# A change to a kernel

A Trainium2 kernel in raw Bass. Each change is traced through the code before it is run; then its result is given, and at the end why.

## The inputs

The reference program's inputs, by name, type and shape:

~~~text
L0_attn_a_hidden_states: float32 [2, 2048, 256]
L0_attn_a_Wq: float32 [256, 256]
L0_attn_a_Wk: float32 [256, 256]
L0_attn_a_Wv: float32 [256, 256]
L0_attn_a_Wc: float32 [256, 256]
L0_attn_a_terrace_mix: float32 [64]
L0_attn_a_index_decays: float32 [16, 64]
L0_attn_a_mega_decays: float32 [16]
L0_attn_b_w_gate: float32 [256, 4]
L0_attn_b_w_q: float32 [256, 128]
L0_attn_b_w_k: float32 [4, 256, 128]
L0_attn_b_w_v: float32 [4, 256, 256]
L0_attn_b_w_gk1: float32 [4, 256, 16]
L0_attn_b_w_gk2: float32 [4, 16, 128]
L0_attn_b_b_gk: float32 [4, 128]
L0_attn_b_w_ks: float32 [256, 128]
L0_attn_b_w_vs: float32 [256, 256]
L0_attn_b_w_gk1s: float32 [256, 16]
L0_attn_b_w_gk2s: float32 [16, 128]
L0_attn_b_b_gks: float32 [128]
L0_attn_b_w_g: float32 [256, 256]
L0_attn_b_w_o: float32 [256, 256]
L0_attn_b_norm_w: float32 [64]
L0_ffn_gate_w: float32 [16, 256]
L0_ffn_w_gate: float32 [16, 256, 128]
L0_ffn_w_up: float32 [16, 256, 128]
L0_ffn_w_down: float32 [16, 128, 256]
L0_ffn_ws_gate: float32 [256, 128]
L0_ffn_ws_up: float32 [256, 128]
L0_ffn_ws_down: float32 [128, 256]
~~~

## The kernel

This version passes the check below. Parts that the changes do not touch are left out, as marked.

~~~python
import numpy as np
import concourse.bass as bass
from concourse import mybir
from contextlib import ExitStack
F32 = mybir.dt.float32
BF16 = mybir.dt.bfloat16
U32 = mybir.dt.uint32
ALU = mybir.AluOpType
ACT = mybir.ActivationFunctionType
AX = mybir.AxisListType
ds = bass.ds
P = 128
B, L, D = 2, 2048, 256
T = B * L
KC = D // P
NT = L // P
LN_EPS = 1e-5
H, DH, SEG = 16, 16, 64
R = L // SEG
HH = H // 2
NOISE_EPS = 1e-5
MASKED = 1.0e30
CW = 512
EV = DH + 1
SCALE = float(DH) ** -0.5
Q_PARTS = ((0, 3), (0, 2), (0, 1))
K_REPS = (3, 2, 1)
SLOTS = 6
class Mem:
# ... lines 30 to 33 left out
    def sb(self, name, shape, dt=F32):
        return self.ctx.enter_context(self.nc.sbuf_tensor(self.tag + name, shape, dt))
    def ps(self, name, shape, dt=F32):
        return self.ctx.enter_context(self.nc.psum_tensor(self.tag + name, shape, dt))
# ... lines 38 to 48 left out
def make_identity(pool, ident, made):
    pool.memset(ident[:, :], 0.0).then_inc(made, 1)
# ... lines 51 to 53 left out
def phase_project(nc, x, wq, wk, wv, q_parts, k_parts, q_full, k_tok, v_tok, terrace_mix, index_decays, mega_decays,
                  tw, eid, decay, stream, sq, sk, kh, vh, vs,
                  ident, identb, mask):
    with ExitStack() as ctx:
        m = Mem(nc, ctx, "pj_")
        G = 4
        W = G * P
# ... lines 61 to 63 left out
        TW = SEG + P
# ... lines 65 to 74 left out
        part = m.sb("part", [P, 2, 4, 3, W], BF16)
# ... lines 76 to 97 left out
        def _(sp):
# ... lines 99 to 108 left out
            for u in range(2):
                sp.dma_start(tmix[u * SEG:(u + 1) * SEG, :], terrace_mix).then_inc(cin, 16)
                sp.dma_start(dec[u * SEG:(u + 1) * SEG, :], index_decays).then_inc(cin, 16)
            sp.dma_start(lam_raw[:, :], mega_decays.to_broadcast([R, H])).then_inc(cin, 16)
            for n in range(NS):
                b, st, u = n // NSB, n % NSB, n % 2
                if n == NSB + 1:
# ... lines 116 to 119 left out
                    for lo, hi in Q_PARTS:
                        for p in range(lo, hi):
                            sp.dma_start(sq[slot * DH:(slot + 1) * DH, 0, :], q_parts[p, 0:DH, :]).then_inc(head_in, 16)
                            slot += 1
                if n == NSB + 2:
                    slot = 0
                    for p, reps in enumerate(K_REPS):
                        for _ in range(reps):
                            sp.dma_start(sk[slot * DH:(slot + 1) * DH, 0, :], k_parts[p, 0:DH, :]).then_inc(head_in, 16)
# ... lines 129 to 131 left out
                    sp.dma_start(vs[0:SEG, 0, EV:NT * EV], v_tok[0, SEG:P, 0:(NT - 1) * EV]).then_inc(head_in, 16)
                    sp.dma_start(vs[SEG:P, 0, :], v_tok[0, 0:SEG, :]).then_inc(head_in, 16)
                for i, j in enumerate(ORDER):
# ... lines 135 to 142 left out
                    sp.dma_start(dst[:, b * D + half:b * D + half + P, st * W:(st + 1) * W].rearrange("s p t -> p s t"),
                                 part[:, u, j, :, :]).then_inc(stored[b][u], 16)
# ... lines 145 to 153 left out
            for j in range(1, P // R):
                sp.dma_start(decay[j * R:(j + 1) * R, :, :], decay[0:R, :, :]).then_inc(spread, 16)
            sp.wait_ge(spread, 16 * (P // R - 1))
# ... lines 157 to 162 left out
        def _(pool):
            pool.memset(eps[:, :], LN_EPS).then_inc(made, 1)
            pool.memset(ident[:, :], 0.0).then_inc(made, 1)
# ... lines 166 to 169 left out
            pool.iota(gap_i[:, :], pattern=[[1, R]], base=-1, channel_multiplier=-1).then_inc(cmade, 1)
# ... lines 171 to 175 left out
            pool.memset(mask32[SEG:P, 0:SEG], MASKED).then_inc(made, 1)
            pool.wait_ge(made, 6)
            pool.tensor_copy(identb[:, :], ident[:, :]).then_inc(made, 1)
# ... lines 179 to 183 left out
            pool.memset(mask[:, 1, 0:SEG], MASKED).then_inc(made, 1)
# ... lines 185 to 187 left out
            for n in range(NS):
                u = n % 2
                for j in range(2):
                    pool.wait_ge(s_c0, 4 * n + j + 3)
                    pool.tensor_tensor(rest[:, u, j, :], full[:, u, j, :], part[:, u, j, 0, :], ALU.subtract).then_inc(g_r, 1)
                for j in range(2):
                    pool.wait_ge(s_c1, 4 * n + j + 3)
                    pool.tensor_tensor(part[:, u, j, 2, :], rest[:, u, j, :], part[:, u, j, 1, :], ALU.subtract).then_inc(g_p2, 1)
            pool.wait_ge(g_p2, 2 * NS)
            pool.wait_ge(cdone, 3 + H)
            pool.affine_select(out=decay[0:R, :, :], in_=decay[0:R, :, :], compare_op=ALU.is_gt, fill=0.0, base=0,
                               pattern=[[0, H], [1, R]], channel_multiplier=-1).then_inc(cut, 1)
        @block.vector
        def _(dve):
# ... lines 202 to 221 left out
            for n in range(NS):
# ... lines 223 to 225 left out
                for i, j in ((0, 2), (1, 3)):
                    dve.wait_ge(s_full, 4 * n + i + 1)
                    nc.vector.tensor_copy(part[:, u, j, 0, :], full[:, u, j, :]).then_inc(s_c0, 1)
# ... lines 229 to 232 left out
                for i, j in ((0, 2), (1, 3)):
                    dve.wait_ge(s_r, 2 * n + i + 1)
                    nc.vector.tensor_copy(part[:, u, j, 1, :], rest[:, u, j, :]).then_inc(s_c1, 1)
                for i, j in ((2, 0), (3, 1)):
                    dve.wait_ge(s_full, 4 * n + i + 1)
                    nc.vector.tensor_copy(part[:, u, j, 0, :], full[:, u, j, :]).then_inc(s_c0, 1)
# ... lines 239 to 244 left out
                for i, j in ((2, 0), (3, 1)):
                    dve.wait_ge(g_r, 2 * n + j + 1)
                    nc.vector.tensor_copy(part[:, u, j, 1, :], rest[:, u, j, :]).then_inc(s_c1, 1)
# ... lines 248 to 255 left out
        def _(act):
            act.wait_ge(made, 1)
            def deviation(n):
                act.wait_ge(s_var, (n + 1) * G)
                nc.scalar.activation(std[:, n, :], mv[:, n, :, 1], ACT.Sqrt, bias=eps[:, 0:1]).then_inc(s_std, 1)
            def normalise(n):
# ... lines 262 to 264 left out
                for t in range(G):
                    ins = nc.scalar.activation(hn[:, t, :], x_s[:, n, t, :], ACT.Identity, bias=nbias[:, n, t:t + 1],
                                               scale=rstd[:, n, t:t + 1])
                ins.then_inc(s_hn, 1)
            def keep_turned(n):
                for k in range(KC):
# ... lines 271 to 273 left out
                    nc.scalar.copy(hT[:, n % 2, k, :], p_T[k][:, :]).then_inc(s_hT, 1)
            def keep_full(n, i):
# ... lines 276 to 280 left out
                nc.scalar.activation(full[:, n % 2, j, :], p_qk[(4 * n + i) % 3][:, :], ACT.Copy,
                                     scale=-SCALE if j < 2 else 1.0).then_inc(s_full, 1)
            def keep_v(n, i):
# ... lines 284 to 287 left out
                nc.scalar.copy(vv[:, b, :, :].rearrange("p h (t e) -> p t h e", e=EV)[:, t0:t0 + 2, :, 0:DH],
                               p_v[:, :, :].rearrange("p t (h e) -> p t h e", h=H)).then_inc(s_vv, 1)
            def keep_k(n, i):
                b, t0 = n // NSB, n % NSB * G + 2 * i
                act.wait_ge(s_kT, 2 * n + i + 1)
                nc.scalar.copy(kk[:, b, :, :].rearrange("p h (t e) -> p t h e", e=DH)[:, t0:t0 + 2, :, :],
                               p_k[i][:, :, :].rearrange("p t (h e) -> p t h e", h=H)).then_inc(s_kk, 1)
# ... lines 295 to 316 left out
            for u in range(2):
                nc.scalar.activation(eid[u * SEG:(u + 1) * SEG, :, u], dec[u * SEG:(u + 1) * SEG, :],
                                     ACT.Exp).then_inc(cdone, 1)
            act.wait_ge(s_lam, 2)
            for h in range(H):
                nc.scalar.activation(decay[0:R, h, :], gap[:, :], ACT.Exp, scale=lam[:, h:h + 1]).then_inc(cdone, 1)
        @block.tensor
        def _(pe):
            pe.wait_ge(made, 3)
            def turn(n):
# ... lines 327 to 329 left out
                for k in range(KC):
                    for t in range(G):
                        ins = nc.tensor.transpose(p_T[k][:, t * P:(t + 1) * P], hn[:, t, k * P:(k + 1) * P], ident[:, :])
# ... lines 333 to 341 left out
            def values(n, i):
                if n or i:
                    pe.wait_ge(s_vv, 2 * n + i)
                for t in range(2):
                    at = (2 * i + t) * P
                    for k in range(KC):
                        ins = nc.tensor.matmul(p_v[:, t, :], hT[:, n % 2, k, at:at + P], wv_s[:, k, :], start=(k == 0),
                                               stop=(k == KC - 1))
                ins.then_inc(s_v, 1)
            def turn_keys(n, i):
# ... lines 352 to 354 left out
                for t in range(2):
                    at = (2 * i + t) * P
                    for half in range(2):
                        ins = nc.tensor.transpose(p_k[i][:, t, half * P:(half + 1) * P],
                                                  full[:, n % 2, 2 + half, at:at + P], ident[:, :])
# ... lines 360 to 362 left out
            for n in range(NS):
# ... lines 364 to 366 left out
                values(n, 0)
                if n + 1 < NS:
                    turn(n + 1)
                values(n, 1)
                turn_keys(n, 0)
                turn_keys(n, 1)
CH = 1024
NQ = 4
KK = 3
QUADS = [(i, 7 - i, 8 + i, NT - 1 - i) for i in range(NQ)]
MISSING = 3.0e38
def phase_attend(nc, q_parts, k_parts, k_tok, v_tok, tw, eid, decay, sq, sk, kh, vh, vs, ident, identb, mask, Y, kv_dram, x, q_full, wc, kvc,
                 q0, x0, wc_s, own, state, keep):
# ... lines 380 to 386 stand in the diff
        NB = CH // P
        NS_B = 3
# ... lines 389 to 395 stand in the diff
            return g // NQ * UH + first[g % NQ] + k
        def unit_end(g):
            return unit(g, 0) + 1 + len(units[g % NQ])
        e_at = [P * t * (t - 1) // 2 for t in range(NT)]
        kvo = m.sb("kvo", [P, NT, KVW])
        E = m.sb("E", [P, P * NT * (NT - 1) // 2 + 4 * P])
        Tt = m.sb("Tt", [P, NQ, NQ, TW])
        TTs = m.sb("TTs", [P, 2, NQ * P])
        mn, rs = m.sb("mn", [P, NQ, NQ, KK]), m.sb("rs", [P, NQ, NQ, KK])
        top, diff = m.sb("top", [P, 2, NQ]), m.sb("diff", [P, 2, NQ, KK])
        f, fr = m.sb("f", [P, NQ, NQ, KK]), m.sb("fr", [P, NQ, KK])
        half = m.sb("half", [P, NQ, P // 2])
        tot, inv = m.sb("tot", [P, 2, NQ]), m.sb("inv", [P, 2, NQ])
        tot2, fi = m.sb("tot2", [P, NQ]), m.sb("fi", [P, NQ, KK])
# ... lines 410 to 416 stand in the diff
        M = m.ps("M", [P, CW])
        s_ready = m.sem("ready")
        qk_in = [m.sem(f"qk_in{u}") for u in range(2)]
        kv_in = [m.sem(f"kv_in{u}") for u in range(2)]
        QK_LOADS, KV_LOADS = 16 * 2 * SLOTS, 16 * 4
        s_S, s_mn, s_E = m.sem("S_written"), m.sem("minima"), m.sem("E_done")
        s_top, s_diff, s_f = m.sem("top"), m.sem("diff"), m.sem("f")
        s_half = m.sem("half_sums")
        s_ds, s_w, s_c2 = m.sem("diag_sums"), m.sem("weights"), m.sem("c2")
        s_tot, s_inv = m.sem("tot"), m.sem("inv")
        s_TT, s_TTs, s_O, s_invt, s_Y = m.sem("TT"), m.sem("TTs"), m.sem("OT"), m.sem("inv_t"), m.sem("Y")
        s_P, s_pc, s_pT, s_pTs = m.sem("pcs_mm"), m.sem("pcs_copy"), m.sem("pcsT_mm"), m.sem("pcsT_copy")
        s_kvo, s_KV, s_kvr, s_K2 = m.sem("kvo"), m.sem("KV"), m.sem("kvr"), m.sem("K2")
        s_own, kvc_in, s_keep = m.sem("own"), m.sem("kvc_in"), m.sem("keep")
        s_den, s_kvn, ahead = m.sem("den"), m.sem("kvn"), m.sem("ahead")
# ... lines 432 to 434 left out
        def _(sp):
            def load_qk(n):
                u, slot = n % 2, 0
                for lo, hi in Q_PARTS:
                    for part in range(lo, hi):
                        sp.dma_start(sq[slot * DH:(slot + 1) * DH, u, :],
                                     q_parts[part, n * DH:(n + 1) * DH, :]).then_inc(qk_in[u], 16)
                        slot += 1
                slot = 0
                for part, reps in enumerate(K_REPS):
                    for _ in range(reps):
                        sp.dma_start(sk[slot * DH:(slot + 1) * DH, u, :],
                                     k_parts[part, n * DH:(n + 1) * DH, :]).then_inc(qk_in[u], 16)
                        slot += 1
            def load_kv(n):
# ... lines 450 to 452 left out
                sp.dma_start(vs[0:SEG, u, EV:NT * EV], v_tok[n, SEG:P, 0:(NT - 1) * EV]).then_inc(kv_in[u], 16)
                sp.dma_start(vs[SEG:P, u, :], v_tok[n, 0:SEG, :]).then_inc(kv_in[u], 16)
            load_qk(1)
            load_kv(1)
            for n in range(NHEAD):
                if n + 2 < NHEAD:
# ... lines 459 to 461 left out
                    sp.wait_ge(s_kvo, n + 1)
                    load_kv(n + 2)
                sp.wait_ge(s_kvn, n + 1)
                sp.dma_start(kv_dram[n, :, :, :].rearrange("d r e -> r d e"),
                             kvn[:, n % 2, :].rearrange("r (d e) -> r d e", d=DH)).then_inc(kv_out[n % 2], 16)
                if n == H + 1:
                    for u in range(2):
                        sp.wait_ge(kv_out[u], 16 * (n // 2 + 1))
                    sp.dma_start(kvc[:, :, :, :], kv_dram[0:H, :, :, :].rearrange("(j h) d r e -> (h d) j r e", j=KC)
                                 ).then_inc(kvc_in, 16)
                    sp.dma_start(q0[:, :, :], q_full[:, 0:4 * P].rearrange("(k p) t -> p k t", k=KC)).then_inc(ahead, 16)
                    sp.dma_start(x0[:, :, :], rows(x, 0, 4)).then_inc(ahead, 16)
                    sp.dma_start(wc_s[:, :, :], wc).then_inc(ahead, 16)
            sp.wait_ge(ahead, 48)
            for u in range(2):
                sp.wait_ge(kv_out[u], 16 * (NHEAD // 2))
# ... lines 478 to 485 stand in the diff
            def differences(g):
                pool.wait_ge(s_top, g + 1)
                pool.tensor_tensor(diff[:, g % 2, :, :], mn[:, g % NQ, :, :],
                                   top[:, g % 2, :].unsqueeze(2).to_broadcast([P, NQ, KK]), ALU.subtract
                                   ).then_inc(s_diff, 1)
            def weights(g):
                q = g % NQ
                pool.wait_ge(s_f, g + 1)
                pool.wait_ge(s_ds, g + 1)
                pool.tensor_tensor(fr[:, :, :], f[:, q, :, :], rs[:, q, :, :], ALU.mult).then_inc(s_w, 1)
# ... lines 496 to 500 left out
                pool.tensor_tensor(fi[:, :, :], f[:, q, :, :], inv[:, g % 2, :].unsqueeze(2).to_broadcast([P, NQ, KK]),
# ... lines 502 to 505 left out
                h = g // NQ % H
                pool.tensor_tensor(c2[:, g % 2, :, :, PAD:PAD + 2],
                                   fi[:, :, :].unsqueeze(3).to_broadcast([P, NQ, KK, 2]),
                                   eid[:, h, :].unsqueeze(1).unsqueeze(1).to_broadcast([P, NQ, KK, 2]),
                                   ALU.mult).then_inc(s_c2, 1)
            def diag_sums(g):
                pool.wait_ge(s_E, unit(g, 0) + 1)
                w = P // 2
                pool.tensor_tensor(half[:, :, 0:w], Tt[:, g % NQ, :, SEG:SEG + w], Tt[:, g % NQ, :, SEG + w:TW], ALU.add
# ... lines 515 to 521 left out
                pool.wait_ge(s_half, step)
                pool.tensor_tensor(rs[:, g % NQ, :, 0], half[:, :, 0], half[:, :, 1], ALU.add).then_inc(s_ds, 1)
            def products(n, t0, t1):
                u = n % 2
                if t0 == 0:
                    if n:
                        pool.wait_ge(kv_in[u], (n // 2 + u) * KV_LOADS)
                    if n:
                        pool.wait_ge(s_KV, n)
# ... lines 531 to 537 stand in the diff
                    ins.then_inc(s_kvo, 1)
            differences(0)
            diag_sums(0)
            for g in range(NG):
                n, q = divmod(g, NQ)
                weights(g)
                if q == 3:
                    products(n, 0, 5)
                elif n and q == 0:
                    products(n - 1, 5, 10)
                elif n and q == 1:
                    products(n - 1, 10, NT)
                if g + 1 < NG:
                    differences(g + 1)
                    diag_sums(g + 1)
            products(NHEAD - 1, 5, NT)
# ... lines 554 to 571 left out
        def _(act):
            act.wait_ge(s_ready, 1)
            def window_exps(g):
                q = g % NQ
                v = unit(g, 0)
                if g >= NQ:
                    act.wait_ge(s_P, g - NQ + 1)
                act.wait_ge(s_mn, v + 1)
                for s in range(NQ):
                    at = s // 2 * CW + s % 2 * TW
                    ins = nc.scalar.activation(Tt[:, q, s, :], S[v % NS_B][:, at:at + TW], ACT.Exp,
                                               bias=mn[:, q, s, 0:1], scale=-1.0)
                ins.then_inc(s_E, 1)
# ... lines 585 to 595 stand in the diff
            def keep_pcs(n):
# ... lines 597 to 603 stand in the diff
                    act.wait_ge(s_KV, n)
                nc.scalar.copy(pcsT[:, :], M[:, :]).then_inc(s_pTs, 1)
            def keep_kvr(n):
# ... lines 607 to 613 stand in the diff
            for g in range(NG):
# ... lines 615 to 620 stand in the diff
                        if k == 1:
                            factors(g)
                        if n and k == 4 and q == 0:
# ... lines 624 to 631 stand in the diff
            keep_kvr(NHEAD - 1)
        @block.vector
        def _(dve):
            nc.vector.tensor_scalar(keep[:, :], tw[:, :], 1.0 / SCALE, -1.0 / SCALE, ALU.mult, ALU.add).then_inc(s_keep, 1)
            dve.wait_ge(s_ready, 1)
            def window_minima(g):
                v = unit(g, 0)
                dve.wait_ge(s_S, v + 1)
                nc.vector.tensor_reduce(
                    mn[:, g % NQ, :, 0].rearrange("p (b s) -> p b s", b=2),
                    S[v % NS_B][:, :].rearrange("p (b c) -> p b c", b=2)[:, :, 0:2 * TW].rearrange(
                        "p b (s c) -> p b s c", s=2), AX.X, ALU.min).then_inc(s_mn, 1)
# ... lines 644 to 652 stand in the diff
                nc.vector.tensor_reduce(top[:, g % 2, :], mn[:, q, :, :], AX.X, ALU.min).then_inc(s_top, 1)
            def inverses(g):
# ... lines 655 to 661 stand in the diff
            def outputs(g):
                n, q = divmod(g, NQ)
                b, h = divmod(n, H)
                o = M[:, 0:NQ * EV].rearrange("p (s e) -> p s e", s=NQ)
                dve.wait_ge(s_O, g + 1)
                nc.vector.reciprocal(inv_t[:, g % 2, :], o[:, :, DH]).then_inc(s_invt, 1)
                dve.wait_ge(s_invt, g + 1)
                for c in range(2):
                    ins = nc.vector.scalar_tensor_tensor(
                        Y[:, b * NT + c * 8 + q:b * NT + c * 8 + 8 - q:7 - 2 * q, h * DH:(h + 1) * DH], o[:, 2 * c:2 * c + 2, 0:DH], tw[:, 0:1],
                        inv_t[:, g % 2, 2 * c:2 * c + 2].unsqueeze(2).to_broadcast([P, 2, DH]), ALU.mult, ALU.mult)
                ins.then_inc(s_Y, 1)
# ... lines 674 to 680 stand in the diff
                if n >= 2:
                    dve.wait_ge(kv_out[u], n // 2 * 16)
                nc.vector.tensor_scalar(kvn[:, u, :], M[0:R, 0:DH * DH], rden[:, 0:1], None, ALU.mult).then_inc(s_kvn, 1)
            window_minima(0)
            for k in range(1, 1 + len(units[0])):
                minima(0, k)
            tops(0)
            for g in range(NG):
                n, q = divmod(g, NQ)
                if g + 1 == NG:
# ... lines 691 to 697 left out
                for k in range(1, 1 + len(units[(g + 1) % NQ])):
# ... lines 699 to 708 left out
            normalise(NHEAD - 1)
        @block.tensor
        def _(pe):
            def window(g):
                n, q = divmod(g, NQ)
                u, v = n % 2, unit(g, 0)
                if q == 0 and n:
                    pe.wait_ge(qk_in[u], (n // 2 + u) * QK_LOADS)
                if v >= NS_B:
                    pe.wait_ge(s_E, v - NS_B + 1)
                for b in range(2):
                    for x in STRIPS:
                        nc.tensor.matmul(S[v % NS_B][x, b * CW:b * CW + 2 * TW], identb[:, x],
                                         mask[:, 1 if q == 0 and b == 0 else 0, :], start=True, stop=True)
                    for s in range(2 * b, 2 * b + 2):
                        t = QUADS[q][s]
                        lo = 0 if t else SEG
                        at = b * CW + s % 2 * TW
                        for x in STRIPS:
                            ins = nc.tensor.matmul(S[v % NS_B][x, at + lo:at + TW],
                                                   sq[:, u, t * P + x.start:t * P + x.stop],
                                                   sk[:, u, t * P - SEG + lo:(t + 1) * P], start=False, stop=True,
                                                   skip_group_check=True)
                ins.then_inc(s_S, 1)
# ... lines 733 to 766 stand in the diff
                u = n % 2
                if q == 0 and n:
                    pe.wait_ge(kv_in[u], (n // 2 + u) * KV_LOADS)
                if g == 0:
                    pe.wait_ge(s_ready, 3)
                pe.wait_ge(s_TTs, g + 1)
                for s, t in enumerate(QUADS[q]):
                    for x in STRIPS:
                        v = vs if x.stop <= SEG else vh
                        ins = nc.tensor.matmul(M[x, s * EV:(s + 1) * EV], TTs[:, g % 2, s * P + x.start:s * P + x.stop],
                                               v[:, u, t * EV:(t + 1) * EV], start=True, stop=True)
                ins.then_inc(s_O, 1)
            touched = set()
            def add_to(j, cols, lhsT, rhs, n):
                ins = nc.tensor.matmul(pcs[j * R:(j + 1) * R, cols[0]:cols[1]].rearrange("p (b c) -> p b c", c=P),
# ... lines 782 to 784 left out
            def sums(g, s, parts):
                n, q = divmod(g, NQ)
                t = QUADS[q][s]
                if s == 0:
                    pe.wait_ge(s_c2, g + 1)
                    if q == 0 and n:
                        pe.wait_ge(s_pc, n)
                ins = None
                if 0 in parts:
                    ins = add_to(t % 4, (t // 4 * P, t // 4 * P + P), c2[:, g % 2, s, 0, PAD - 2 * t:PAD - 2 * t + R],
                                 Tt[:, q, s, SEG:TW].unsqueeze(1), n)
                for j, (c0, w) in enumerate(chunks(t)):
                    if j not in parts:
                        continue
                    for x in range(min(4, w // P)):
                        nb = (w // P - x + 3) // 4
                        at = e_at[t] + c0 + x * P
                        ins = add_to(x, (2 * j * P, (2 * j + nb) * P),
                                     c2[:, g % 2, s, 1 + j, PAD - 2 * t:PAD - 2 * t + R],
                                     E[:, at:at + nb * 4 * P].rearrange("p (b c) -> p b c", c=4 * P)[:, :, 0:P], n)
                if s == NQ - 1 and 1 in parts:
                    ins.then_inc(s_P, 1)
            def turn_pcs(n):
                pe.wait_ge(s_pc, n + 1)
                pe.wait_ge(s_Y, min(n * NQ + NQ + 2, NG))
# ... lines 810 to 831 stand in the diff
            def next_sums(g, s, parts):
                if g >= 1:
                    sums(g - 1, s, parts)
            def next_scores(g, k):
                if g + 1 < NG and k <= len(units[(g + 1) % NQ]):
                    scores(g + 1, k)
            for g in range(NG):
# ... lines 839 to 869 stand in the diff
        m = Mem(nc, ctx, "mg_")
        G = 2
        W = G * P
        NS = T // W
        SS = W // SEG
        LW = 2 * W
        ident = m.sb("ident", [P, P])
        kvc1 = m.sb("kvc1", [P, KC, R, DH])
        qs, x_s = m.sb("qT", [P, KC, T - LW]), m.sb("x", [P, (T - LW) // P, D])
# ... lines 879 to 885 left out
        varied, half, rstd, shift, nbias = (m.sb(k, [P, NR]) for k in ("varied", "half", "rstd", "shift", "nbias"))
# ... lines 887 to 891 left out
        def queries(n, k, t, s):
            at = n * W + t * P + s * SEG
            return q0[:, k, at:at + SEG] if at < LW else qs[:, k, at - LW:at - LW + SEG]
# ... lines 895 to 897 left out
        def _(sp):
            for c in range(1, NS // 2):
                at = slice((c - 1) * LW, c * LW)
# ... lines 901 to 903 left out
                if c == 1:
                    sp.dma_start(kvc1[:, :, :, :], kv_dram[H:2 * H, :, :, :].rearrange("(j h) d r e -> (h d) j r e", j=KC)
                                 ).then_inc(kv_in, 16)
        @block.gpsimd
        def _(pool):
            pool.memset(ident[:, :], 0.0).then_inc(made, 1)
            pool.wait_ge(made, 1)
            pool.affine_select(out=ident[:, :], in_=ident[:, :], compare_op=ALU.not_equal, fill=1.0, base=0,
# ... lines 912 to 938 left out
        def _(act):
            for n in range(NS):
# ... lines 941 to 943 left out
                nc.scalar.copy(yT[:, n % 2, :, :], p_T[n % 2][:, :, :]).then_inc(s_yT, 1)
                if n >= 7 and n % 2 and (n - 7) // 2 < K:
                    k = (n - 7) // 2
                    act.wait_ge(s_rstd, 4 * (k + 1))
                    for a in range(k * 4, (k + 1) * 4):
                        nc.scalar.activation(hx[:, a, 0:D], Y[:, a, :], ACT.Identity, bias=nbias[:, a:a + 1],
                                             scale=rstd[:, a:a + 1]).then_inc(s_hn, 1)
# ... lines 951 to 1037 left out
def phase_moe(nc, acc, tw, gate, w_gu, w_down, xs, yb, memory_rows, x_out, tag, hx, K):
    with ExitStack() as ctx:
# ... lines 1040 to 1042 left out
        W = G * P
# ... lines 1044 to 1051 left out
        ident = m.sb("ident", [P, P])
# ... lines 1053 to 1065 left out
        varied, half = m.sb("varied", [P, NTT]), m.sb("half", [P, NTT])
# ... lines 1067 to 1080 left out
        before, step_at = m.sb("before", [P, NE]), m.sb("step_at", [P, NE])
# ... lines 1082 to 1213 left out
        def _(act):
            def front(n):
                act.wait_ge(s_rstd, 4 * (1 + sum(n >= z for _, z in SETS)))
                for t in range(G):
                    nc.scalar.activation(hx[:, n * G + t, 0:D], acc[:, n * G + t, :], ACT.Identity,
                                         bias=nbias[:, n * G + t:n * G + t + 1],
                                         scale=rstd[:, n * G + t:n * G + t + 1]).then_inc(s_hn, 1)
# ... lines 1221 to 1225 left out
            for n in range(NS):
                u = n % 2
                for k in range(KC):
# ... lines 1229 to 1231 left out
                    nc.scalar.copy(hT[:, u, k, :], p_T[k][:, :]).then_inc(s_hT, 1)
# ... lines 1233 to 1237 left out
                nc.scalar.activation(ex[:, :, :], p_l[:, 0:G * NE].rearrange("p (g e) -> p g e", g=G), ACT.Exp,
                                     scale=-1.0).then_inc(s_ex, 1)
# ... lines 1240 to 1246 left out
            for t in range(NTILE + 1):
                if t < NTILE:
# ... lines 1249 to 1251 left out
                    nc.scalar.copy(xT[:, t % 2, :, :].rearrange("p k t -> p (k t)"), p_T[t % 2][:, 0:D]).then_inc(s_xTs, 1)
# ... lines 1253 to 1261 left out
        def _(dve):
# ... lines 1263 to 1284 left out
            for n in range(NS):
# ... lines 1286 to 1330 left out
                nc.vector.tensor_reduce(slot_f[:, :, :], mine[:, :, :, :], AX.X, ALU.add).then_inc(s_chain, 1)
# ... lines 1332 to 1353 left out
            nc.vector.tensor_reduce(pe_j[:, :], before[:, :], AX.X, ALU.add).then_inc(s_spread, 1)
            nc.vector.tensor_tensor(step_at[:, :], step_at[:, :], before[:, :], ALU.mult).then_inc(s_spread, 1)
            dve.wait_ge(s_spread, 3)
            nc.vector.tensor_reduce(row_j[:, :], step_at[:, :], AX.X, ALU.add).then_inc(s_spread, 1)
            nc.vector.tensor_scalar(spread[:, 0, :], ident[:, :], pe_j[:, 0:1], None, ALU.mult).then_inc(s_spread, 1)
# ... lines 1359 to 1362 left out
            nc.vector.tensor_scalar(spread[:, 1, :], ident[:, :], row_j[:, 0:1], None, ALU.mult).then_inc(s_spread, 1)
# ... lines 1364 to 1404 left out
        def _(pe):
# ... lines 1406 to 1500 left out
            def turn_h(t):
# ... lines 1502 to 1504 left out
                nc.tensor.transpose(bank[2 + t % 2][:, 0:P], hd[:, t % 2, :], ident[:, :]).then_inc(s_hT2, 1)
# ... lines 1506 to 1528 left out
GH, GK, GV = 4, 32, 64
# ... lines 1530 to 1532 left out
def phase_route(nc, acc, tw_f, yb, w_gate, gx, hT_dram, tw_dram, weights, w_gk1t, w_gk2, w12):
    with ExitStack() as ctx:
# ... lines 1535 to 1537 left out
        W = G * P
# ... lines 1539 to 1541 left out
        ident = m.sb("ident", [P, P])
# ... lines 1543 to 1546 left out
        half = m.sb("half", [P, NTT])
# ... lines 1548 to 1659 left out
        def _(act):
            act.wait_ge(made, 14)
            def front(n):
                t0 = first_tile(n)
                act.wait_ge(s_rstd, 4 * (1 + sum(n >= z for _, z in SETS)))
                for t in range(G):
                    at = n * G + t
                    nc.scalar.activation(hx[:, t0 + t, 0:D], acc[:, t0 + t, :], ACT.Identity,
                                         bias=nbias[:, at:at + 1], scale=rstd[:, at:at + 1]).then_inc(s_hn, 1)
            def keep(n):
                u = n % 2
                for k in range(KC):
# ... lines 1672 to 1675 left out
                    nc.scalar.copy(hT[:, u, k, :], p_T[k][:, :]).then_inc(s_hT, 1)
            front(0)
            keep(0)
            for n in range(NS):
                act.wait_ge(s_dist, n + 1)
                nc.scalar.activation(ex[:, :, :], dist[:, :, :], ACT.Exp).then_inc(s_ex, 1)
# ... lines 1682 to 1685 left out
            for e in range(MS):
                act.wait_ge(w12_mm, e + 1)
                nc.scalar.copy(w12[:, e, :, :].rearrange("p k n -> p (k n)"), p_T[e % 2][:, 0:KC * P]).then_inc(w12_in, 1)
        @block.vector
        def _(dve):
# ... lines 1691 to 1714 left out
            for n in range(NS):
# ... lines 1716 to 1719 left out
                nc.vector.tensor_reduce(mx[:, :], logit, AX.X, ALU.max).then_inc(s_chain, 1)
# ... lines 1721 to 1726 left out
                nc.vector.tensor_reduce(esum[:, :], ex[:, :, :], AX.X, ALU.add).then_inc(s_chain, 1)
# ... lines 1728 to 1774 left out
                nc.vector.tensor_reduce(slot_f[:, :, :], mine[:, :, :, :], AX.X, ALU.add).then_inc(s_tw, 1)
# ... lines 1776 to 1836 left out
def phase_gla(nc, gx, hT_dram, wq, wk, wv, w12, bg, yb, o_dram, ident, later, won, wo, nw):
    with ExitStack() as ctx:
        m = Mem(nc, ctx, "gl_")
        U = 4
        UP = U * P
        BK = 64
        BH = BK // 2
        NCHUNK = CAP // P
        NG = NCHUNK * (B + 1)
        NSTATE = B * NM + B
        BLOCKS = (4, 8, 16, 32, 64)
        BASE, TOP = 0, len(BLOCKS) + 1
# ... lines 1849 to 1864 left out
        X, Y = m.sb("X", [P, 2, TOP + 1, UP]), m.sb("Y", [P, 2, TOP + 1, UP])
# ... lines 1866 to 1870 left out
        small = m.sb("small", [P, 2, GH, 2, BK])
# ... lines 1872 to 1875 left out
        S = m.ps("S", [P, GH, 512])
        O = m.ps("O", [P, 512])
        GB = [m.ps(f"GB{j}", [P, 512]) for j in range(3)]
        def part(lo, width):
# ... lines 1880 to 1885 left out
        turned = [m.sem(f"turned{u}") for u in range(2)]
# ... lines 1887 to 1890 left out
        s_sc, s_mask, s_diag, s_far, s_cross, s_out, s_y, s_pu, s_S, s_bd = (
            m.sem(k) for k in ("sc", "mask", "diag", "far", "cross", "out", "y", "pu", "S", "bd"))
# ... lines 1893 to 1911 left out
        def _(sp):
# ... lines 1913 to 1920 left out
            def load_turned(a):
                if a >= 2:
                    sp.wait_ge(s_v, 2 * (a - 2) + 2)
                for k in range(KC):
                    for c in range(2):
                        sp.dma_start(hT[:, a % 2, k, 2 * c:2 * c + 2, :], hT_v[a // (B + 1), k, c]).then_inc(turned[a % 2], 16)
# ... lines 1927 to 2036 left out
        def _(act):
# ... lines 2038 to 2046 left out
            def gates(a):
# ... lines 2048 to 2050 left out
                if shared(a):
                    nc.scalar.activation(zb[:, :], GB[2][:, :], ACT.Identity, bias=bg[:, NM:NM + 1]).then_inc(s_zb, 1)
                else:
                    for u in range(U):
                        ins = nc.scalar.activation(zb[:, u * P:(u + 1) * P], GB[2][:, u * P:(u + 1) * P], ACT.Identity,
                                                   bias=bg[:, u:u + 1])
# ... lines 2057 to 2060 left out
                nc.scalar.activation(az[:, :], az[:, :], ACT.Exp, scale=-1.0).then_inc(s_gate, 1)
                act.wait_ge(s_gate, 3 * a + 2)
                nc.scalar.activation(ln[:, :], az[:, :], ACT.Ln, bias=1.0).then_inc(s_gate, 1)
            def exp_whole(a):
# ... lines 2065 to 2069 left out
                nc.scalar.activation(eP[:, :], c[:, :], ACT.Exp, scale=1.0 / GATE_NORM).then_inc(s_ex, 1)
            def exps(a):
                act.wait_ge(s_r, a + 1)
                nc.scalar.activation(eR[:, :], r[:, :], ACT.Exp, scale=1.0 / GATE_NORM).then_inc(s_ex, 1)
                act.wait_ge(s_d, 3 * a + 3)
                nc.scalar.activation(eD[:, :], d[:, :], ACT.Exp, scale=1.0 / GATE_NORM).then_inc(s_ex, 1)
                nc.scalar.activation(eN[:, :], d[:, :], ACT.Exp, scale=-1.0 / GATE_NORM).then_inc(s_ex, 1)
            def carry(a, levels):
                z = a % 2
                for i in levels:
# ... lines 2080 to 2089 left out
                    nc.scalar.copy(x1[:, :, 0:s], x0[:, :, 0:s]).then_inc(s_Xc, 1)
# ... lines 2091 to 2096 left out
            def keep_far(i, p):
# ... lines 2098 to 2100 left out
                nc.scalar.copy(A[0:BK, p, :, :, BK:P], far_at[0:BK, :, :, :]).then_inc(s_far, 1)
# ... lines 2102 to 2108 left out
            def keep_kE(i):
# ... lines 2110 to 2112 left out
                nc.scalar.copy(kE[:, :, :].rearrange("p u k -> p (u k)"), O[:, :]).then_inc(s_kE, 1)
            def keep_y(i, p):
# ... lines 2115 to 2121 left out
                nc.scalar.copy(ysb[:, q % NY, :, :].rearrange("p v n -> p (v n)"), O[:, :]).then_inc(s_y, 1)
# ... lines 2123 to 2285 left out
        def _(pe):
# ... lines 2287 to 2305 left out
            def gate(a):
                if shared(a):
                    pe.wait_ge(turned[a % 2], (a // (B + 1) // 2 + 1) * 64)
# ... lines 2309 to 2465 left out
def phase_final(nc, acc, hT_dram, o_dram, yb, ident, wg, won, tw, hT, hx):
    with ExitStack() as ctx:
        m = Mem(nc, ctx, "fn_")
        G = 4
        W = G * P
        NS = T // W
        NB = 3
        half = m.sb("half", [P, G * GH])
# ... lines 2474 to 2478 left out
        sq, silu = m.sb("sq", [P, 2, G * D]), m.sb("silu", [P, 2, G * D])
# ... lines 2480 to 2487 left out
        s_g, s_silu, s_mix, s_sq, s_gated, s_inv, s_y = (
            m.sem(k) for k in ("g", "silu", "mix", "sq", "gated", "inv", "y"))
# ... lines 2490 to 2535 left out
        def _(act):
# ... lines 2537 to 2552 left out
            for n in range(NS):
                for k in range(KC):
# ... lines 2555 to 2557 left out
                    nc.scalar.copy(yT[:, k, :], p_T[:, k, :]).then_inc(s_yT, 1)
# ... lines 2559 to 2562 left out
            for a in range(G):
                nc.scalar.activation(hx[:, a, 0:D], acc[:, a, :], ACT.Identity, bias=nbias[:, a:a + 1],
                                     scale=rstd[:, a:a + 1]).then_inc(s_hn, 1)
# ... lines 2566 to 2661 left out
def build(nc, a, ctx):
# ... lines 2663 to 2669 left out
    Y = whole(nc.sbuf_tensor("stream", [P, B * NT, D], F32))
    tw = whole(nc.sbuf_tensor("stream_tw", [P, NTT, TOPK], F32))
    with ExitStack() as shared:
        gate_w = shared.enter_context(nc.sbuf_tensor("am_gate", [P, 1], F32))
        eid = shared.enter_context(nc.sbuf_tensor("am_eid", [P, H, 2], F32))
        decay = shared.enter_context(nc.sbuf_tensor("am_decay", [P, H, R], F32))
        sq = shared.enter_context(nc.sbuf_tensor("am_sq", [SLOTS * DH, 2, L], BF16))
        sk = shared.enter_context(nc.sbuf_tensor("am_sk", [SLOTS * DH, 2, L], BF16))
# ... lines 2678 to 2680 left out
        ident = shared.enter_context(nc.sbuf_tensor("am_ident", [P, P], F32))
# ... lines 2682 to 2700 left out
    with ExitStack() as shared:
        def tile(name, shape):
            return shared.enter_context(nc.sbuf_tensor("ready_" + name, shape, F32))
        ident, wg, won = tile("ident", [P, P]), tile("wg", [P, KC, D]), tile("won", [P, KC, D])
        wo, nw = tile("wo", [P, KC, D]), tile("nw", [P, 1])
        tw_b, hT = tile("tw_b", [P, NTT, TOPK]), tile("hT", [P, 2, KC, 4 * P])
        with ExitStack() as kept:
            def early(name, shape):
                return kept.enter_context(nc.sbuf_tensor("ready_" + name, shape, F32))
# ... lines 2710 to 2722 left out
def kernel(**inputs):
    import concourse.bacc as bacc
    from concourse.bass_utils import run_bass_kernel_spmd
    def chunks(w):
        return np.ascontiguousarray(w.reshape(KC, P, -1).transpose(1, 0, 2))
    def stacked(w, shared):
        return np.concatenate([w, shared[None]]).reshape(len(w) + 1, KC, P, -1).transpose(2, 0, 1, 3)
    def part(prefix):
# ... lines 2731 to 2767 left out
~~~

## The check

Each version is built for the chip and then run in the instruction-level simulator with its race detector on. The run must end, and the outputs must be finite and agree with the reference within bounds. A version can fail by a data race, a semaphore race, a deadlock, NaN or inf, wrong values, a read of memory that it has not written, or a refusal by the build. The simulator fills memory that was never written with NaN and refuses most reads of bytes that still belong to an earlier tile.

## Change 1, to the kernel above

~~~diff
--- before.py
+++ after.py
@@ -380,7 +380,7 @@
     with ExitStack() as ctx:
         m = Mem(nc, ctx, "at_")
         TW = SEG + P
-        KVW = DH * DH + 1
+        KVW = DH * DH
         NHEAD = B * H
         NG = NHEAD * NQ
         PAD = R - 2
@@ -389,7 +389,13 @@
         STRIPS = [slice(x, x + R) for x in range(0, P, R)]
         def chunks(t):
             return [(c, min(CH, t * P - c)) for c in range(0, t * P, CH)]
-        units = [[(s, j, c0, w) for s, t in enumerate(QUADS[q]) for j, (c0, w) in enumerate(chunks(t))] for q in range(NQ)]
+        def blocks(q):
+            every = [(s, j, c0, w) for s, t in enumerate(QUADS[q]) for j, (c0, w) in enumerate(chunks(t))]
+            small = [[b for b in every if b[3] == w] for w in sorted({b[3] for b in every if b[3] <= CW})]
+            paired = [pair for pair in small if len(pair) == 2]
+            alone = [[b] for b in every if not any(b in pair for pair in paired)]
+            return alone + paired
+        units = [blocks(q) for q in range(NQ)]
         first = [sum(1 + len(u) for u in units[:q]) for q in range(NQ + 1)]
         UH = first[NQ]
         def unit(g, k):
@@ -410,7 +416,7 @@
         c2 = m.sb("c2", [P, 2, NQ, KK, 2 * PAD + 2])
         inv_t = m.sb("inv_t", [P, 2, NQ])
         pcs_s, pcsT = m.sb("pcs_s", [P, CW]), m.sb("pcsT", [P, CW])
-        kvr, kvn = m.sb("kvr", [P, KVW]), m.sb("kvn", [R, 2, DH * DH])
+        kvr, kvn = m.sb("kvr", [P, KVW + 1]), m.sb("kvn", [R, 2, DH * DH])
         den, rden = m.sb("den", [R, 1]), m.sb("rden", [R, 1])
         S = [m.ps(f"S{j}", [P, CH]) for j in range(NS_B)]
         pcs = m.ps("pcs", [P, CW])
@@ -478,8 +484,7 @@
         @block.gpsimd
         def _(pool):
             pool.memset(mn[:, :, :, :], MISSING)
-            pool.memset(rs[:, :, :, :], 0.0)
-            pool.memset(kvo[:, :, DH * DH:KVW], 1.0).then_inc(s_ready, 1)
+            pool.memset(rs[:, :, :, :], 0.0).then_inc(s_ready, 1)
             pool.memset(c2[:, :, :, :, :], 0.0).then_inc(s_ready, 1)
             pool.memset(vs[0:SEG, :, 0:EV], 0.0).then_inc(s_ready, 1)
             pool.wait_ge(s_ready, 3)
@@ -531,7 +536,7 @@
                 k3 = kh[:, u, :].rearrange("p (t d) -> p t d", t=NT)
                 v3 = vh[:, u, :].rearrange("p (t e) -> p t e", t=NT)
                 for t in range(t0, t1):
-                    ins = pool.tensor_tensor(kvo[:, t, 0:DH * DH].rearrange("p (d e) -> p d e", d=DH),
+                    ins = pool.tensor_tensor(kvo[:, t, :].rearrange("p (d e) -> p d e", d=DH),
                                              k3[:, t, :].unsqueeze(2).to_broadcast([P, DH, DH]),
                                              v3[:, t, 0:DH].unsqueeze(1).to_broadcast([P, DH, DH]), ALU.mult)
                 if t1 == NT:
@@ -585,11 +590,13 @@
             def exps(g, k):
                 q = g % NQ
                 v = unit(g, k)
-                s, j, c0, w = units[q][k - 1]
-                at = e_at[QUADS[q][s]] + c0
                 act.wait_ge(s_mn, v + 1)
-                nc.scalar.activation(E[:, at:at + w], S[v % NS_B][:, 0:w], ACT.Exp, bias=mn[:, q, s, 1 + j:2 + j],
-                                     scale=-1.0, accum_out=rs[:, q, s, 1 + j:2 + j]).then_inc(s_E, 1)
+                for i, (s, j, c0, w) in enumerate(units[q][k - 1]):
+                    at = e_at[QUADS[q][s]] + c0
+                    ins = nc.scalar.activation(E[:, at:at + w], S[v % NS_B][:, i * CW:i * CW + w], ACT.Exp,
+                                               bias=mn[:, q, s, 1 + j:2 + j], scale=-1.0,
+                                               accum_out=rs[:, q, s, 1 + j:2 + j])
+                ins.then_inc(s_E, 1)
             def factors(g):
                 act.wait_ge(s_diff, g + 1)
                 nc.scalar.activation(f[:, g % NQ, :, :], diff[:, g % 2, :, :], ACT.Exp, scale=-1.0).then_inc(s_f, 1)
@@ -597,7 +604,8 @@
                 act.wait_ge(s_P, (n + 1) * NQ)
                 if n:
                     act.wait_ge(s_pT, n)
-                nc.scalar.copy(pcs_s[:, :], pcs[:, :]).then_inc(s_pc, 1)
+                    act.wait_ge(s_K2, n)
+                nc.scalar.activation(pcs_s[:, :], pcs[:, :], ACT.Copy, accum_out=kvr[:, KVW:KVW + 1]).then_inc(s_pc, 1)
             def keep_pcsT(n):
                 act.wait_ge(s_pT, n + 1)
                 if n:
@@ -607,7 +615,7 @@
                 act.wait_ge(s_KV, n + 1)
                 if n:
                     act.wait_ge(s_K2, n)
-                nc.scalar.copy(kvr[:, :], M[:, 0:KVW]).then_inc(s_kvr, 1)
+                nc.scalar.copy(kvr[:, 0:KVW], M[:, 0:KVW]).then_inc(s_kvr, 1)
             window_exps(0)
             for k in range(1, 1 + len(units[0])):
                 exps(0, k)
@@ -615,6 +623,8 @@
                 n, q = divmod(g, NQ)
                 if g + 1 < NG:
                     window_exps(g + 1)
+                    if n and q == 3:
+                        keep_kvr(n - 1)
                     last = len(units[(g + 1) % NQ])
                     for k in range(1, 1 + last):
                         exps(g + 1, k)
@@ -624,8 +634,6 @@
                             keep_pcs(n - 1)
                         if n and k == 5 and q == 1:
                             keep_pcsT(n - 1)
-                        if n and k == 5 and q == 2:
-                            keep_kvr(n - 1)
             factors(NG - 1)
             keep_pcs(NHEAD - 1)
             keep_pcsT(NHEAD - 1)
@@ -644,9 +652,16 @@
             def minima(g, k):
                 q = g % NQ
                 v = unit(g, k)
-                s, j, c0, w = units[q][k - 1]
+                at = [s * KK + 1 + j for s, j, c0, w in units[q][k - 1]]
+                w = units[q][k - 1][0][3]
                 dve.wait_ge(s_S, v + 1)
-                nc.vector.tensor_reduce(mn[:, q, s, 1 + j:2 + j], S[v % NS_B][:, 0:w], AX.X, ALU.min).then_inc(s_mn, 1)
+                if len(at) == 1:
+                    nc.vector.tensor_reduce(mn[:, q, :, :].rearrange("p s k -> p (s k)")[:, at[0]:at[0] + 1],
+                                            S[v % NS_B][:, 0:w], AX.X, ALU.min).then_inc(s_mn, 1)
+                else:
+                    nc.vector.tensor_reduce(mn[:, q, :, :].rearrange("p s k -> p (s k)")[:, at[0]:at[1] + 1:at[1] - at[0]],
+                                            S[v % NS_B][:, :].rearrange("p (i c) -> p i c", i=2)[:, :, 0:w], AX.X, ALU.min
+                                            ).then_inc(s_mn, 1)
             def tops(g):
                 q = g % NQ
                 dve.wait_ge(s_mn, unit_end(g))
@@ -655,7 +670,7 @@
                 dve.wait_ge(s_tot, g + 1)
                 nc.vector.reciprocal(inv[:, g % 2, :], tot[:, g % 2, :]).then_inc(s_inv, 1)
             def keep_transposed(g):
-                dve.wait_ge(s_TT, 2 * g + 2)
+                dve.wait_ge(s_TT, g + 1)
                 if g >= 2:
                     dve.wait_ge(s_O, g - 1)
                 nc.vector.tensor_copy(TTs[:, g % 2, :], M[:, :]).then_inc(s_TTs, 1)
@@ -674,7 +689,7 @@
             def normalise(n):
                 u = n % 2
                 dve.wait_ge(s_K2, n + 1)
-                nc.vector.tensor_scalar(den[:, :], M[0:R, DH * DH:KVW], NOISE_EPS, None, ALU.add).then_inc(s_den, 1)
+                nc.vector.tensor_scalar(den[:, :], M[0:R, KVW:KVW + 1], NOISE_EPS, None, ALU.add).then_inc(s_den, 1)
                 dve.wait_ge(s_den, 2 * n + 1)
                 nc.vector.reciprocal(rden[:, :], den[:, :]).then_inc(s_den, 1)
                 dve.wait_ge(s_den, 2 * n + 2)
@@ -733,34 +748,34 @@
             def scores(g, k):
                 n, q = divmod(g, NQ)
                 u, v = n % 2, unit(g, k)
-                s, j, c0, w = units[q][k - 1]
-                t = QUADS[q][s]
                 if v >= NS_B:
                     pe.wait_ge(s_E, v - NS_B + 1)
-                for c in range(0, w, CW):
-                    cw = min(CW, w - c)
-                    for x in STRIPS:
-                        ins = nc.tensor.matmul(S[v % NS_B][x, c:c + cw], sq[:, u, t * P + x.start:t * P + x.stop],
-                                               sk[:, u, c0 + c:c0 + c + cw], start=True, stop=True)
+                for i, (s, j, c0, w) in enumerate(units[q][k - 1]):
+                    t = QUADS[q][s]
+                    for c in range(0, w, CW):
+                        cw = min(CW, w - c)
+                        at = i * CW + c
+                        for x in STRIPS:
+                            ins = nc.tensor.matmul(S[v % NS_B][x, at:at + cw], sq[:, u, t * P + x.start:t * P + x.stop],
+                                                   sk[:, u, c0 + c:c0 + c + cw], start=True, stop=True)
                 ins.then_inc(s_S, 1)
-            def transposes(g, e):
+            def turned(g):
                 q = g % NQ
-                if e == 0:
-                    pe.wait_ge(s_E, unit(g, 0) + 1)
-                    if g:
-                        pe.wait_ge(s_Y, g)
-                    if g >= NQ and q == 2:
-                        pe.wait_ge(s_pTs, g // NQ)
-                    if g >= NQ and q == 3:
-                        pe.wait_ge(s_kvr, g // NQ)
-                    if g >= 2 * NQ and q == 0:
-                        pe.wait_ge(s_kvn, g // NQ - 1)
-                else:
-                    pe.wait_ge(s_TT, 2 * g + 1)
-                half = slice(e * SEG, (e + 1) * SEG)
+                pe.wait_ge(s_E, unit(g, 0) + 1)
+                if g:
+                    pe.wait_ge(s_Y, g)
+                if g >= NQ and q == 2:
+                    pe.wait_ge(s_pTs, g // NQ)
+                if g >= NQ and q == 3:
+                    pe.wait_ge(s_kvr, g // NQ)
+                if g >= 2 * NQ and q == 0:
+                    pe.wait_ge(s_kvn, g // NQ - 1)
                 for s in range(NQ):
-                    ins = nc.tensor.transpose(M[:, s * P + e * SEG:s * P + (e + 1) * SEG],
-                                              Tt[half, q, s, e * SEG:e * SEG + P], ident[half, half])
+                    for e in range(2):
+                        for x in STRIPS:
+                            ins = nc.tensor.matmul(M[x, s * P + e * SEG:s * P + (e + 1) * SEG],
+                                                   Tt[:, q, s, e * SEG + x.start:e * SEG + x.stop],
+                                                   ident[:, e * SEG:(e + 1) * SEG], start=True, stop=True)
                 ins.then_inc(s_TT, 1)
             def values(g):
                 n, q = divmod(g, NQ)
@@ -810,22 +825,26 @@
                 if n == NHEAD - 1:
                     pe.wait_ge(s_kvn, n)
                 for j in range(4):
-                    ins = nc.tensor.transpose(M[:, j * P:(j + 1) * P], pcs_s[:, j * P:(j + 1) * P], ident[:, :])
+                    for x in STRIPS:
+                        ins = nc.tensor.matmul(M[x, j * P:(j + 1) * P], pcs_s[:, j * P + x.start:j * P + x.stop], ident[:, :],
+                                               start=True, stop=True)
                 ins.then_inc(s_pT, 1)
-            def products(n):
-                pe.wait_ge(s_pTs, n + 1)
-                pe.wait_ge(s_kvo, n + 1)
-                pe.wait_ge(s_Y, min(n * NQ + NQ + 3, NG))
-                for t in range(NT):
+            def products(n, part):
+                if part == 0:
+                    pe.wait_ge(s_pTs, n + 1)
+                    pe.wait_ge(s_kvo, n + 1)
+                    pe.wait_ge(s_Y, min(n * NQ + NQ + 3, NG))
+                for t in range(part * NT // 2, (part + 1) * NT // 2):
                     j = t % 4
                     ins = nc.tensor.matmul(M[j * R:(j + 1) * R, 0:KVW],
                                            pcsT[:, t // 4 * P + j * R:t // 4 * P + (j + 1) * R], kvo[:, t, :],
                                            start=(t < 4), stop=(t >= NT - 4))
-                ins.then_inc(s_KV, 1)
+                if part == 1:
+                    ins.then_inc(s_KV, 1)
             def decayed(n):
                 pe.wait_ge(s_kvr, n + 1)
                 pe.wait_ge(s_Y, min(n * NQ + NQ + 4, NG))
-                nc.tensor.matmul(M[0:R, 0:KVW], decay[:, n % H, :], kvr[:, :], start=True, stop=True).then_inc(s_K2, 1)
+                nc.tensor.matmul(M[0:R, 0:KVW + 1], decay[:, n % H, :], kvr[:, :], start=True, stop=True).then_inc(s_K2, 1)
             window(0)
             for k in range(1, 1 + len(units[0])):
                 scores(0, k)
@@ -839,31 +858,31 @@
                 n, q = divmod(g, NQ)
                 if g + 1 < NG:
                     window(g + 1)
+                if n and q == 3:
+                    products(n - 1, 1)
                 next_sums(g, 0, (0, 1))
                 next_scores(g, 1)
-                transposes(g, 0)
+                turned(g)
+                next_scores(g, 2)
                 next_sums(g, 1, (0, 1))
-                next_scores(g, 2)
-                transposes(g, 1)
                 next_sums(g, 2, (0,))
                 next_scores(g, 3)
+                values(g)
                 next_sums(g, 2, (1,))
-                values(g)
                 next_scores(g, 4)
-                next_sums(g, 3, (0,))
+                next_sums(g, 3, (0, 1))
                 next_scores(g, 5)
-                next_sums(g, 3, (1,))
                 if n and q == 1:
                     turn_pcs(n - 1)
                 if n and q == 2:
-                    products(n - 1)
+                    products(n - 1, 0)
                 if n and q == 3:
                     decayed(n - 1)
-                next_scores(g, 6)
             for s, parts in ((0, (0, 1)), (1, (0, 1)), (2, (0, 1)), (3, (0, 1))):
                 sums(NG - 1, s, parts)
             turn_pcs(NHEAD - 1)
-            products(NHEAD - 1)
+            products(NHEAD - 1, 0)
+            products(NHEAD - 1, 1)
             decayed(NHEAD - 1)
 def phase_merge(nc, x, q_full, Y, kvc, q0, x0, wc_s, kv_dram, own, state, keep, hx, K):
     with ExitStack() as ctx:
~~~

### Trace

1. The hunks, in order.
   - `KVW` goes from 257 to 256, narrowing `kvo` and the products.
   - `units` comes from `blocks(q)`, which pairs equal small blocks. This changes `first`, `UH`, `unit()` and the S slots.
   - `kvr` is `[P, KVW + 1]` = 257.
   - The Pool memset of the `kvo` ones column goes, and `rs` carries the `s_ready` increment.
   - Pool `products` writes `kvo[:, t, :]`.
   - `exps` loops over one or two blocks, with one `s_E` increment.
   - `keep_pcs` gains `s_K2` and an accumulator into `kvr[:, 256]`. `keep_kvr` copies 256 columns.
   - The ACT call of `keep_kvr(n - 1)` moves from q == 2, k == 5 to q == 3, after `window_exps(g + 1)`.
   - `minima` reduces pairs. `keep_transposed` waits `s_TT` at g + 1. `normalise` reads column 256.
   - PE: `scores` handles pairs. `turned` replaces `transposes`. `turn_pcs` uses matmuls. `products` splits in two. `decayed` is 257 wide. The loop is reordered, and `next_scores(g, 6)` is dropped.

2. Unit lists.
   - q=0, tiles 0, 7, 8, 15: widths 896, 1024, 1024, 896, so 4 units.
   - q=1, tiles 1, 6, 9, 14: 768, 1024, 1024, 768 alone and a pair of 128, so 5.
   - q=2, tiles 2, 5, 10, 13: four alone and a pair of 256, so 5.
   - q=3, tiles 3, 4, 11, 12: two of 1024, a pair of 384 and a pair of 512, so 4.

   `UH` = 5+6+6+5 = 22. PE calls k = 1..5, so every unit is scored. On ACT, k == 4 under q == 0 and k == 5 under q == 1 fall in lists of 5, so `keep_pcs` and `keep_pcsT` still occur. The vector loop's inner conditions are left out.

3. Does a pair stay within its banks? Block i sits at column i*512 with w ≤ 512, so each matmul output stays in one bank. For the q=1 pair, `at` = [1, 8] and the slice 1:9:7 names 1 and 8, the slots whose values `exps` reads as bias. For the 512 pair, `at` = [4, 11] gives 4:12:7. Output and input both have two entries, and the `s_E`, `s_mn` and `s_S` counts remain one per unit.

4. `s_ready`: `rs`, `c2` and `vs` give 3, and the waits for 1 and 3 are met. The ones column has no reader left, since `kvo` is now 256 wide.

5. The denominator. Formerly the ones column summed pcsT over keys and blocks. Row j*32+r of `pcs` belongs to quadrant j, and its sum over the 512 columns covers the same tiles. Column 256 of `kvr` is written by `keep_pcs(n)` after `s_K2` ≥ n, so `decayed(n - 1)` has finished reading it. `decayed(n)` waits `s_kvr` ≥ n + 1, posted by a later ACT instruction. ACT is strict FIFO by the Trainium skill (TensorE: Matmul & The Clock Gate).

6. `turned`: out[x, e*64+c] sums Tt[p, e*64+x] times ident[p, e*64+c], which is Tt[e*64+c, e*64+x], what the half transposes gave. The full partition contraction multiplies other rows by 0; they hold exponentials of minimum minus score, at most 1, so no NaN enters. `turn_pcs` gives pcs_s[c, j*128+x] likewise. Each output starts at 0, 32, 64 or 96.

7. Does another use of M cut the split `products` group? Part 0 comes at the end of g = 4n+2, after `s_Y` ≥ 4n+3, so outputs(4n+2) has read M. Part 1 comes in g = 4n+3 after `window(g + 1)`, which writes S only. `start` is set for t = 0..3, once per quadrant, and t = 8..15 accumulate. Nothing between writes M, and `s_KV` rises once, at part 1. `turned` at q=3 then overwrites M only after `s_kvr` ≥ g // 4.

8. `s_kvr` by hand, since its producer moved. ACT code now reads:
   `if g + 1 < NG:` / `window_exps(g + 1)` / `if n and q == 3:` / `keep_kvr(n - 1)`.
   - NHEAD = 32, NG = 128.
   - First trip, g = 7 (n=1): g + 1 = 8 < 128, so `keep_kvr(0)` waits `s_KV` ≥ 1. PE part 1 of head 0 is in its iteration 7, ahead of `turned(7)`. `s_kvr` becomes 1, and `turned(7)` wants 7 // 4 = 1. Met.
   - Middle trip, g = 63 (n=15): `keep_kvr(14)` makes 15, and `turned(63)` wants 15. Met.
   - g = 123 (n=30): `keep_kvr(29)` makes 30, and `turned(123)` wants 30. Met.
   - Last, g = 127 (n=31, q=3): g + 1 = 128 is not below NG, so the body is skipped and `keep_kvr(30)` is never issued.

9. Is head 30 kept elsewhere on ACT? After the loop come `factors(NG - 1)`, `keep_pcs(NHEAD - 1)`, `keep_pcsT(NHEAD - 1)` and `keep_kvr(NHEAD - 1)`. The old call at q == 2, g = 126, is removed. Nothing keeps head 30.

10. Can the final `keep_kvr(31)` supply the count of 31? PE at g = 127 issues `products(30, 1)` and sums(126), then `turned(127)`, with `if g >= NQ and q == 3: pe.wait_ge(s_kvr, g // NQ)`, a wait for 31 against a value of 30. ACT reaches `keep_kvr(31)` only past `keep_pcs(31)`, which waits `s_P` ≥ 128. The 128th `s_P` increment comes from sums(127, 3, ...), behind `turned(127)` on PE. `keep_pcs(31)` also waits `s_K2` ≥ 31, which is `decayed(30)`, likewise behind `turned(127)`. PE waits on ACT and ACT on PE, for ever, on every schedule.

11. Does anything stop earlier? `keep_kvr(n - 1)` behind `window_exps(g + 1)` needs PE `window(g + 1)`, issued before part 1. Pool `products(n, 0, 5)` at g = 4n+3 waits `s_KV` ≥ n, met by part 1 in the same PE iteration. `keep_pcs(n - 1)` at g = 4n waits `s_K2` ≥ n - 1, from `decayed(n - 2)` in PE iteration 4n - 1. No cycle shows in these before g = 127. For `s_P`, the last matmul of sums s=3 with parts (0, 1) is in chunk 1, which tiles 12 to 15 all have, so the window's reuse of `Tt` and `E` stays guarded.

12. Weighing. The pairing, the transposes by matmul, the denominator and the split accumulation trace correctly on the printed lines. The moved `keep_kvr` falls under the `g + 1 < NG` guard, so the copy for head 30 is lost and `s_kvr` stops at 30 while PE needs 31. The forecast is a deadlock in the last quad of the last head, certain and independent of timing.

Verdict before the run: it deadlocks (chance of passing: 3 in 100).

### Result

The version deadlocked.

~~~text
DeadlockException: Deadlock detected!
simulate(): machine quiescent with 40 timeline(s) still parked — deadlock:
  Core 0: PE waits for ACT, ACT waits for PE.
  Core 0: PE is stuck at I-31224 (Matmult, kernel.py:776): at_kvr (Sem128) is 30 and must be >= 31. ACT I-8746 (TensorCopy, kernel.py:618) would add 1, but comes 5 instructions after I-8739, where ACT is stuck.
  Core 0: ACT is stuck 
~~~

## Trying a fix

Step 8 found the fault, and steps 9 and 10 closed the loop. PE's I-31224 is `turned(127)`, with `at_kvr` at 30 against 31. ACT's I-8746 is the copy of `keep_kvr(31)`, behind the stuck I-8739. The repair must issue `keep_kvr(30)`, here outside the `g + 1 < NG` guard.

~~~diff
--- before.py
+++ after.py
@@ -624,6 +624,7 @@
                 if g + 1 < NG:
                     window_exps(g + 1)
-                    if n and q == 3:
-                        keep_kvr(n - 1)
+                if n and q == 3:
+                    keep_kvr(n - 1)
+                if g + 1 < NG:
                     last = len(units[(g + 1) % NQ])
                     for k in range(1, 1 + last):
~~~

At g = 127 ACT now waits for `s_KV` at 31, which `products(30, 1)` posts before `turned(127)`, so `s_kvr` reaches 31 in time. `factors(127)` still follows, in the order of the other heads, and nothing printed makes that product wait for it. Earlier trips keep their order and the final count is 32. No space is added. The unreached tail and the output values, never compared yet, carry the remaining risk. Chance of passing: 88 in 100.

The patched version passed the check.

The run confirms the cure under the check: simulated, not run on a chip, the patched version ended with outputs within bounds. The patch gives up no part of the change and adds no wait beyond those inside `keep_kvr`: trips before g = 127 keep their instruction order, and the last one gains only the missing call, which is its waits and its copy. The hunks passed together, so none is proven alone.

## Why change 1 failed

The rule comes from the code: a wait needs an increment that does not itself depend on that wait. Before the change the guard was harmless to this call. It stood under q == 2, so its last turn was g = 126, where 127 < 128 holds, and ACT issued the copy before its trip g = 127. A chip would hang too (not run), because the engines' streams meet only through semaphores.

The trace in hindsight. Steps 8 to 10 decided it: the guard's last trip, the missing copy after the loop and the circle through `s_P` and `s_K2`. Recounted and holding: the lists of 4, 5, 5 and 4 units, `UH` = 22, slots 1, 8 and 4, 11, NG = 128, and 127 // 4 = 31 against 30. One clause of step 10 is false: before `turned(127)` PE issues only the `s == 0` part of sums(126), by `next_sums(g, 0, (0, 1))`, and the other parts come after it. The circle stands all the same, because the 128th `s_P` increment also comes after `turned(127)`. The failing run reached head 31's last quad, which agrees with step 11 that nothing blocks earlier. The patched version, which keeps all the rest of the change, supports the view that pairing, the matmul transposes, the denominator column and the split group are sound together under this check. The order inside the vector loop rests on left-out lines, as step 2 says.

To carry over. When a call that increments a semaphore moves under a guard such as `g + 1 < NG`, count its calls for the last trip too. Check that every increment that some wait needs is still issued, and on its own engine ahead of anything that depends on it.
